# Second norm of all eight token blocks moved into the SSM phase, with a fifth x slot and two DMA queues for early block transposes

A Trainium2 kernel in Tile, reviewed for correctness before it was run.

## The reference

~~~python
import numpy as np
import jax
import jax.numpy as jnp
def _softmax(x, axis=-1):
    return jax.nn.softmax(x, axis=axis)
def _gelu(x):
    return jax.nn.gelu(x, approximate=True)
def _silu(x):
    return jax.nn.silu(x)
def _sigmoid(x):
    return jax.nn.sigmoid(x)
def _layernorm(x, axis=-1, eps=1e-05):
    m = jnp.mean(x, axis=axis, keepdims=True)
    v = jnp.var(x, axis=axis, keepdims=True)
    return (x - m) / jnp.sqrt(v + eps)
def _scatter_add(tgt, idx, src, axis=0):
    return tgt.at[idx].add(src)
def _segment_sum(src, seg, n):
    return jax.ops.segment_sum(src, seg, n)
kernel_name = 'mk_cond_seq_d1_seqx_r2_a9e13e'
def setup_inputs(seed: int=0):
    np.random.seed(seed)
    _w = jnp.asarray
    def _rec_inputs():
        import jax
        import jax.numpy as jnp
        _rk = jax.random.key(seed)
        x = 7.22e-05 + 1 * jax.random.normal(jax.random.fold_in(_rk, 1), (2, 2048, 512), jnp.float32)
        _lenS = 2048 - jax.random.randint(jax.random.fold_in(_rk, 7), (2,), 0, max(1, 2048 // 4) + 1, jnp.int32)
        _lenS2 = 2048 - jax.random.randint(jax.random.fold_in(_rk, 8), (2,), 0, max(1, 2048 // 4) + 1, jnp.int32)
        cond_1024 = 0.0061147 + 1.02565 * jax.random.normal(jax.random.fold_in(_rk, 11), (2, 512), jnp.float32)
        return (x, cond_1024)
    x, cond_1024 = _rec_inputs()
    def _L0_cond_setup():
        import jax, jax.numpy as jnp
        import numpy as np
        DIM = 512
        FF_MULT = 2
        EPS = 1e-06
        def _ln(x):
            mu = jnp.mean(x, axis=-1, keepdims=True)
            var = jnp.mean(jnp.square(x - mu), axis=-1, keepdims=True)
            return (x - mu) * jax.lax.rsqrt(var + EPS)
        key = jax.random.key(seed)
        ks = jax.random.split(key, 12)
        b, n, d = (4, 1024, DIM)
        h = FF_MULT * d
        s = lambda fan_in: 1.0 / np.sqrt(fan_in)
        return {'x': jax.random.normal(ks[0], (b, n, d), jnp.float32), 't': jax.random.normal(ks[1], (b, d), jnp.float32), 'ada_w': jax.random.normal(ks[2], (d, 6 * d), jnp.float32) * s(d), 'ada_b': jnp.zeros((6 * d,), jnp.float32), 'ssm_w1': jax.random.normal(ks[3], (d, d), jnp.float32) * s(d), 'ssm_b1': jnp.zeros((d,), jnp.float32), 'ssm_w2': jax.random.normal(ks[4], (d, d), jnp.float32) * s(d), 'ssm_b2': jnp.zeros((d,), jnp.float32), 'ff_w1': jax.random.normal(ks[5], (d, h), jnp.float32) * s(d), 'ff_b1': jnp.zeros((h,), jnp.float32), 'ff_w2': jax.random.normal(ks[6], (h, d), jnp.float32) * s(h), 'ff_b2': jnp.zeros((d,), jnp.float32)}
    _L0_cond_all = _L0_cond_setup()
    _L0_cond_in = {k: v for k, v in _L0_cond_all.items() if k in ('ada_w', 'ada_b', 'ssm_w1', 'ssm_b1', 'ssm_w2', 'ssm_b2', 'ff_w1', 'ff_b1', 'ff_w2', 'ff_b2')}
    del _L0_cond_all
    return {'x': x, 'cond_1024': cond_1024, 'L0_cond_ada_w': _L0_cond_in['ada_w'], 'L0_cond_ada_b': _L0_cond_in['ada_b'], 'L0_cond_ssm_w1': _L0_cond_in['ssm_w1'], 'L0_cond_ssm_b1': _L0_cond_in['ssm_b1'], 'L0_cond_ssm_w2': _L0_cond_in['ssm_w2'], 'L0_cond_ssm_b2': _L0_cond_in['ssm_b2'], 'L0_cond_ff_w1': _L0_cond_in['ff_w1'], 'L0_cond_ff_b1': _L0_cond_in['ff_b1'], 'L0_cond_ff_w2': _L0_cond_in['ff_w2'], 'L0_cond_ff_b2': _L0_cond_in['ff_b2']}
def reference(x, cond_1024, L0_cond_ada_w, L0_cond_ada_b, L0_cond_ssm_w1, L0_cond_ssm_b1, L0_cond_ssm_w2, L0_cond_ssm_b2, L0_cond_ff_w1, L0_cond_ff_b1, L0_cond_ff_w2, L0_cond_ff_b2):
    import jax
    import jax.numpy as jnp
    def _L0_cond_ref(x, t, ada_w, ada_b, ssm_w1, ssm_b1, ssm_w2, ssm_b2, ff_w1, ff_b1, ff_w2, ff_b2):
        import jax, jax.numpy as jnp
        import numpy as np
        DIM = 512
        FF_MULT = 2
        EPS = 1e-06
        def _ln(x):
            mu = jnp.mean(x, axis=-1, keepdims=True)
            var = jnp.mean(jnp.square(x - mu), axis=-1, keepdims=True)
            return (x - mu) * jax.lax.rsqrt(var + EPS)
        emb = jnp.dot(jax.nn.silu(t), ada_w) + ada_b
        shift_msa, scale_msa, gate_msa, shift_mlp, scale_mlp, gate_mlp = jnp.split(emb, 6, axis=-1)
        norm = _ln(x) * (1.0 + scale_msa[:, None]) + shift_msa[:, None]
        h = jax.nn.gelu(jnp.dot(norm, ssm_w1) + ssm_b1, approximate=False)
        ssm_out = jnp.dot(h, ssm_w2) + ssm_b2
        x = x + gate_msa[:, None] * ssm_out
        norm2 = _ln(x) * (1.0 + scale_mlp[:, None]) + shift_mlp[:, None]
        hf = jax.nn.gelu(jnp.dot(norm2, ff_w1) + ff_b1, approximate=True)
        ff_out = jnp.dot(hf, ff_w2) + ff_b2
        x = x + gate_mlp[:, None] * ff_out
        return x
    x = _L0_cond_ref(x, cond_1024, L0_cond_ada_w, L0_cond_ada_b, L0_cond_ssm_w1, L0_cond_ssm_b1, L0_cond_ssm_w2, L0_cond_ssm_b2, L0_cond_ff_w1, L0_cond_ff_b1, L0_cond_ff_w2, L0_cond_ff_b2)
    return x
_drawn_inputs = setup_inputs
def setup_inputs(seed=0):
    import zlib
    import numpy as np
    out = dict(_drawn_inputs(seed))
    spreads = {'L0_cond_ada_b': (0.0, 0.1),
     'L0_cond_ssm_b1': (0.0, 0.1),
     'L0_cond_ssm_b2': (0.0, 0.1),
     'L0_cond_ff_b1': (0.0, 0.1),
     'L0_cond_ff_b2': (0.0, 0.1)}
    factors = {}
    for name, (base, spread) in spreads.items():
        noise = np.random.default_rng([zlib.crc32(name.encode()), seed]).standard_normal(out[name].shape)
        drawn = base * np.exp(spread * noise) if base else spread * noise
        out[name] = jnp.asarray(drawn.astype(out[name].dtype))
    for name, factor in factors.items():
        out[name] = (out[name] * factor).astype(out[name].dtype)
    return out
~~~

## The kernel before

This version passed the check below.

Parts that the change does not touch are left out, as marked.

~~~python
from contextlib import ExitStack
import numpy as np
import concourse.bass as bass
import concourse.tile as tile
from concourse import mybir
from concourse._compat import with_exitstack
from concourse.masks import make_identity
F32 = mybir.dt.float32
AF = mybir.ActivationFunctionType
ALU = mybir.AluOpType
EPS = 1e-06
class Op:
    __slots__ = ("n", "engs", "fn", "cost", "lat", "shared", "size", "deps", "succ", "late", "on", "start", "end", "note", "ins")
class Plan:
    HOP = 70.0
    ISSUE, FLIGHT, LANDING, RATE = 640.0, 1300.0, 700.0, 330.0
    BULK, SOON = 1 << 17, 25000.0
    AHEAD = 2500.0
    def __init__(self, nc):
        self.nc = nc
        self.engines = {"p": nc.tensor, "v": nc.vector, "a": nc.scalar, "g": nc.gpsimd, "s": nc.sync}
        self.ops, self.wrote, self.read, self.known = [], {}, {}, {}
        self.stage = ""
    def cells(self, ap):
        name, space = ap.tensor.name, str(ap.space)
        if bass.MemoryType.PSUM in space:
            return (name,)
        key = (name, ap.offset, tuple(map(tuple, ap.ap)))
        if key in self.known:
            return self.known[key]
        dims = [tuple(d) for d in ap.ap]
        if bass.MemoryType.DRAM in space:
            first, unit, groups = ap.offset, 128, (0,)
# ... lines 34 to 39 left out
        for stride, count in dims:
            if stride and count > 1:
                at = (at[:, None] + stride * np.arange(count)[None, :]).ravel()
        found = tuple((name, g, int(c)) for c in np.unique(at // unit) for g in groups)
        self.known[key] = found
        return found
# ... lines 46 to 61 left out
        self.ops.append(op)
        return op
    def order(self):
        ops = self.ops
        for op in ops:
            if op.engs == "p":
                op.deps = {d for d in op.deps if ops[d].engs != "p"}
            for d in op.deps:
                ops[d].succ.append(op.n)
        t, due = 0.0, {}
        for op in ops:
            if op.engs == "p":
                due[op.n] = t
                t += op.cost["p"]
        for _ in range(2):
            for op in reversed(ops):
                late = due.get(op.n, 1e9)
                for s in op.succ:
                    late = min(late, ops[s].late - self.HOP - min(op.lat.values()) - op.size / self.RATE)
                op.late = late
            self.simulate()
            wait = self.anchor.start - due[self.anchor.n]
            due = {n: t + wait for n, t in due.items()}
        return sorted(ops, key=lambda op: (op.start, op.n))
    def simulate(self):
        ops, hop = self.ops, self.HOP
        left, ready = [len(op.deps) for op in ops], [0.0] * len(ops)
        free = dict.fromkeys("pvags", 0.0)
        self.lock, pipe = 0.0, dict.fromkeys("as", 0.0)
        tensor = [op for op in ops if op.engs == "p"]
        at, pools, found = 0, {e: [] for e in "vags"}, {}
        done = [False] * len(ops)
        def enter(op):
            if op.size > self.BULK and op.engs == "s" and op.late < 1e8:
                ready[op.n] = max(ready[op.n], op.late - self.SOON)
            for e in op.engs:
                if e != "p":
                    pools[e].append(op)
                    found.pop(e, None)
        def choose(e):
            pool = pools[e]
            if not pool:
                return None
            now = max(free[e], min(ready[op.n] for op in pool))
            can = [op for op in pool if ready[op.n] <= now]
            def rank(op):
                return op.late + (self.AHEAD if e == "v" and len(op.engs) > 1 else 0.0), op.n
            op = min(can, key=rank)
            if e in op.shared and self.lock > now:
                other = [o for o in can if e not in o.shared and now + o.cost[e] <= self.lock + 150]
                if other:
                    op = min(other, key=rank)
            end = now + op.cost[e]
            for u in pool:
                if now < ready[u.n] < end and u.late < min(end, op.late):
                    return (max(ready[u.n], self.lock if e in u.shared else 0.0), u)
            return (max(now, self.lock) if e in op.shared else now, op)
        for op in ops:
            if not op.deps:
                enter(op)
        count = len(ops)
        while count:
            best = None
            if at < len(tensor) and not left[tensor[at].n]:
                best = (max(free["p"], ready[tensor[at].n]), -1.0, "p", tensor[at])
            for e in "avgs":
                if e not in found:
                    found[e] = choose(e)
                c = found[e]
                if c and (best is None or (c[0], c[1].late) < best[:2]):
                    best = (c[0], c[1].late, e, c[1])
            start, _, e, op = best
            op.on, op.start = e, start
            free[e] = start + op.cost[e]
            if op.size:
                pipe[e] = max(start + self.FLIGHT, pipe[e]) + op.size / self.RATE
                op.end = pipe[e] + self.LANDING
            else:
                op.end = start + op.lat[e]
            if e in op.shared:
                self.lock = start + op.cost[e]
                found.clear()
            if e == "p":
                at += 1
            else:
                for x in op.engs:
                    pools[x].remove(op)
                    found.pop(x, None)
            count -= 1
            for s in op.succ:
                o = ops[s]
                gap = 0.0 if o.engs == e and not op.size else hop
                ready[s] = max(ready[s], op.end + gap)
                left[s] -= 1
                if not left[s] and o.engs != "p":
                    enter(o)
@with_exitstack
def kernel_body(
    ctx: ExitStack,
    tc: tile.TileContext,
    x: bass.AP,
    cond: bass.AP,
    ada_w: bass.AP,
    ada_b: bass.AP,
    w1: bass.AP,
    b1: bass.AP,
    w2: bass.AP,
    b2: bass.AP,
    fw1: bass.AP,
    fb1: bass.AP,
    fw2: bass.AP,
    fb2: bass.AP,
    out: bass.AP,
):
    nc = tc.nc
    P = 128
    B, N, D = x.shape
    H = fw1.shape[1]
    KD, KH = D // P, H // P
    C = 4
    TB = C * P
    HT = TB // 2
    NBLK = B * N // TB
    PER_B = N // TB
    G = 32
    SOON = (0, 1, 3, 5, 7)
    M = P // G
    W = 2 * P
    const = ctx.enter_context(tc.tile_pool(name="const", bufs=1))
    dram = ctx.enter_context(tc.tile_pool(name="dram", bufs=1, space=bass.MemoryType.DRAM))
    psum = ctx.enter_context(tc.tile_pool(name="psum", bufs=1, space=bass.MemoryType.PSUM))
    ctx.enter_context(tc.manual_schedule())
    plan = Plan(nc)
    x_blk = x.flatten_outer_dims().rearrange("(i p c) d -> i p c d", p=P, c=C)
    out_blk = out.flatten_outer_dims().rearrange("(i p c) d -> i p c d", p=P, c=C)
    def cols(ap):
        n = 1
        for d in ap.shape[1:]:
            n *= d
        return n
    def in_psum(*aps):
        return any(bass.MemoryType.PSUM in str(a.space) for a in aps)
    def tt(e, o, a, b, f):
        n, ps = cols(o), in_psum(a, b)
        cost = {"v": n / 0.96 + 70, "g": 2.12 * n + 145}
        plan.add(
            e,
            lambda E: E.tensor_tensor(o, a, b, f),
            [o],
            [a, b],
            cost,
            {"v": cost["v"] + 85, "g": cost["g"] + 45},
            "g" if ps else "vg",
        )
    def small(e, fn, o, ins, cost=None):
        cost = cost or {"v": 110, "g": 210}[e]
        plan.add(e, fn, [o], ins, {e: cost}, {e: cost + 75}, "g")
    def act(o, a, func, bias=0.0, scale=1.0):
        n = cols(o)
        ptrs = [p for p in (bias, scale) if not isinstance(p, float)]
        cost = n / 1.4 + (155, 215, 340)[len(ptrs)]
        plan.add(
            "a",
            lambda E: E.activation(o, a, func, bias=bias, scale=scale),
            [o],
            [a] + ptrs,
            {"a": cost},
            {"a": cost + 90},
        )
    def copy(o, a):
        cost = cols(o) / 1.4 + 150
        plan.add("a", lambda E: E.copy(o, a), [o], [a], {"a": cost}, {"a": cost + 60})
    def mm(o, lhsT, rhs, start, stop, at=None):
        n = cols(rhs)
        if at is None:
            cost = {128: 223.0, 256: 431.6, 512: 853.0}.get(n, 2 * (n / 1.2 + 3))
            kw = {}
        else:
            cost, kw = 68.0, {"tile_position": at}
        plan.add(
            "p",
            lambda E: E.matmul(o, lhsT, rhs, start=start, stop=stop, skip_group_check=True, **kw),
            [o],
            [lhsT, rhs],
            {"p": cost},
            {"p": cost + 165},
        )
    def turn_by_pe(o, a, identity, start, stop):
        plan.add(
            "p",
            lambda E: E.matmul(o, a, identity, start=start, stop=stop, is_transpose=True, skip_group_check=True),
            [o],
            [a, identity],
            {"p": 120.0},
            {"p": 290.0},
        )
    def dma(o, a, q="s"):
        size = max(cols(o.unsqueeze(0)), 1) * 4
        outs = [o] if o.tensor.name in scratch else []
        ins = [a] if a.tensor.name in scratch else []
        plan.add(q, lambda E: E.dma_start(out=o, in_=a), outs, ins, {q: plan.ISSUE}, {q: 2000.0}, size=size)
    def memset(o, value):
        cost = cols(o) * 0.5 + 150
        plan.add("g", lambda E: E.memset(o, value), [o], [], {"g": cost}, {"g": cost + 50}, "g")
    scratch = set()
    def region(name, kb):
        t = const.tile([P, kb * 256], F32, tag=name, name=name)
        scratch.add(t.tensor.name)
        return t
    def kept(name, *shape):
        t = const.tile([P, *shape], F32, tag=name, name=name)
        scratch.add(t.tensor.name)
        return t
    def far(name, *shape):
        t = dram.tile(list(shape), F32, tag=name, name=name)
        scratch.add(t.tensor.name)
        return t
    def kb(t, at, n):
        return t[:, at * 256 : (at + n) * 256]
    def cut(t, form, **sizes):
        return t.rearrange(form, **sizes)
    turned_r, ring_r, hidden_r = region("turned", 28), region("ring", 27), region("hidden", 32)
    near_r, far_r, rows_r = region("near", 27), region("far", 27), region("rows", 16)
    fw2_r = region("fw2", 43)
    banks = []
    for n in range(8):
        t = psum.tile([P, 2 * HT], F32, tag=f"bank{n}", name=f"bank{n}")
        scratch.add(t.tensor.name)
        banks.append(t)
    def pair(bank):
        return cut(banks[bank], "p (j t) -> p j t", j=2)
    x1_d = [far(f"x1_{i}", P, C, D) for i in range(NBLK)]
    turned_d = {i: far(f"turned_{i}", P, C, D) for i in SOON}
    fw1_d = far("fw1_parts", 7, P, 7, W)
    gates_d = {g: far(f"gates_{g}", B, D) for g in (2, 5)}
    slots = [kb(far_r, 16, 8), kb(ring_r, 14, 8), kb(rows_r, 0, 8), kb(rows_r, 8, 8)]
    xs = [cut(slots[i % 4], "p (c d) -> p c d", c=C) for i in range(NBLK)]
    turned = [cut(kb(turned_r, 8 * (i % 2), 8), "p (a r) -> p a r", a=C) for i in range(NBLK)]
    turned_s = [
        cut(kb(turned_r, 16 + 6 * (i % 2), 6), "p (s a k r) -> p s a k r", s=3, a=C, k=2) for i in range(NBLK)
    ]
    w1_t = cut(kb(ring_r, 0, 8), "p (k d) -> p k d", k=KD)
    w1_s = cut(kb(ring_r, 8, 6), "p (s k d) -> p s k d", s=3, k=2)
    w2_t = [cut(kb(near_r, at, 8), "p (k d) -> p k d", k=KD) for at in (0, 14)]
    w2_s = cut(kb(near_r, 8, 6), "p (s k d) -> p s k d", s=3, k=2)
    hA = [cut(kb(hidden_r, 8 * (i % 2), 8), "p (k t) -> p k t", k=KD) for i in range(NBLK)]
    hA_s = [cut(kb(hidden_r, 16 + 6 * (i % 2), 6), "p (s k t) -> p s k t", s=3, k=2) for i in range(NBLK)]
    blocks = [kb(far_r, 8 * n, 8) for n in range(2)]
    ada_t = [cut(kb(fw2_r, 8 * g, 8), "p (k n) -> p k n", k=KD) for g in range(5)]
    ada_t.append(ada_t[0])
    rows_t = fw2_r[:, 40 * 256 : 40 * 256 + P]
    picks = cut(kb(fw2_r, 41, 2), "p (m q) -> p m q", m=M)
    ident = kb(far_r, 24, 1)[:, :P]
    silu = cut(kb(far_r, 24, 1)[:, P:], "p (k g) -> p k g", k=KD)
    gate_b = {g: kb(hidden_r, 28, 1)[:, n * P : (n + 1) * P] for n, g in enumerate((2, 5))}
    gate_rows = {g: kb(hidden_r, 29, 1)[:, n * P : (n + 1) * P] for n, g in enumerate((2, 5))}
    gb2 = [kb(ring_r, 22, 2), kb(ring_r, 24, 2)]
    gate_sb = kb(near_r, 22, 2)
    gb5 = [kept(f"gb5_{b}", D) for b in range(B)]
    leaf_row = kept("leaf_row", 3, P)
    cols_t = kept("cols", 64)
    mods = {g: kept(f"mod_{g}", KD, B) for g in (0, 1, 3, 4)}
    half_t = kept("half", C)
    marks = [kept(f"marks_{n}", 60) for n in range(4)]
    R_COND, R_ADA = 0, B * KD
    R_B1 = R_ADA + ada_w.shape[1] // P
    R_FB1 = R_B1 + KD
    ROWS = R_FB1 + KH
    b1T, fb1T = cols_t[:, R_B1:R_FB1], cols_t[:, R_FB1:ROWS]
    def thirds(t):
        return [t[:, n] for n in range(3)]
    def first(q, s, e="vg", cuts=1):
        parts(e, s[0], q["21"], q["22"], ALU.add, cuts)
        parts(e, s[1], s[0], q["11"], ALU.subtract, cuts)
        parts(e, q["21"], q["11"], q["21"], ALU.subtract, cuts)
        parts(e, s[2], q["12"], s[1], ALU.subtract, cuts)
        return {"P1": q["11"], "P2": q["12"], "P3": s[2], "P4": q["22"], "P5": s[0], "P6": s[1], "P7": q["21"]}
    def second(q, s, e="vg", cuts=1):
        parts(e, s[0], q["12"], q["11"], ALU.subtract, cuts)
        parts(e, s[1], q["22"], s[0], ALU.subtract, cuts)
        parts(e, q["12"], q["22"], q["12"], ALU.subtract, cuts)
        parts(e, s[2], q["21"], s[1], ALU.subtract, cuts)
        return {"P1": q["11"], "P2": q["21"], "P3": q["22"], "P4": s[2], "P5": s[0], "P6": s[1], "P7": q["12"]}
    def parts(e, o, a, b, f, cuts):
        n = o.shape[1] // cuts
        for r in [slice(c * n, (c + 1) * n) for c in range(cuts)]:
            tt(e, o[:, r], a[:, r], b[:, r], f)
    CARRIED = ("P1", "P5", "P6", "P2", "P7", "P3", "P4")
    def load_x(i, pieces=1, xs=xs):
        for s in range(pieces):
            c = slice(s * C // pieces, (s + 1) * C // pieces)
            dma(xs[i][:, c], x_blk[i][:, c])
    def load_ada(g):
        dma(ada_t[g], ada_w[:, g * D : (g + 1) * D].rearrange("(k p) n -> p k n", p=P))
    def load_w(t, w, q="s"):
        dma(t, w.rearrange("(k p) n -> p k n", p=P), q)
    def load_row(t, row):
        dma(t, row.unsqueeze(0).to_broadcast([P, row.shape[-1]]))
    def rows_of(g, bank):
        plan.stage = f"rows {g}"
        pa = banks[bank]
        w = cut(ada_t[g], "p k (n m q) -> p k m n q", n=KD, q=G)
        for k in range(KD):
            for m in range(M):
                mm(pa[m * G : (m + 1) * G, :P], silu[:, k, :], w[:, k, m], k == 0, k == KD - 1, (0, m * G))
        return pa
    def modulation(g, bank):
        pa = rows_of(g, bank)
        o, a = pa[:, P : 2 * P], pa[:, :P]
        plan.add("v", lambda E: E.transpose(o, a), [o], [a], {"v": 210}, {"v": 290})
        src = cut(o, "p (n q) -> p n q", n=KD)[:, :, :B]
        bias = cols_t[:, R_ADA + g * KD : R_ADA + (g + 1) * KD].unsqueeze(2).to_broadcast([P, KD, B])
        small("v", lambda E: E.tensor_tensor(mods[g], src, bias, ALU.add), mods[g], [src, bias])
    def gate_rows_of(g, bank):
        pa = rows_of(g, bank)
        tt("v", gate_rows[g], pa[:, :P], gate_b[g], ALU.add)
        to = gates_d[g].rearrange("b (n m q) -> m b n q", n=KD, q=G)
        for m in range(M):
            dma(to[m], cut(gate_rows[g][m * G : m * G + B, :], "p (n q) -> p n q", n=KD))
    def first_gate(bank):
        for m in range(M):
            mm(cut(banks[bank], "p (n m q) -> p m n q", n=KD, q=G)[:, m], picks[:, m, :], gate_rows[2], True, True)
        return banks[bank]
    def gate(g, b, bank):
        if (g, b) == (2, 0):
            return first_gate(bank)
        load_row(gate_sb, gates_d[g][b])
        if bank is None:
            return gate_sb
        copy(banks[bank], gate_sb)
        return banks[bank]
    def gate_bias(t, g_ps, row):
        load_row(t, row)
        tt("v", t, g_ps, t, ALU.mult)
        tt("vg", t[:, D // 2 :], t[:, D // 2 :], t[:, : D // 2], ALU.subtract)
    norms = [0]
    def stats(xt):
        t = marks[norms[0] % 4]
        norms[0] += 1
        mv = cut(t[:, :8], "p (c two) -> p c two", c=C)
        for c in range(C):
            st, src, dst = t[:, 8 + 6 * c : 14 + 6 * c], xt[:, c, :], mv[:, c, :]
            plan.add("v", lambda E, st=st, src=src: E.bn_stats(st, src), [st], [src], {"v": 694}, {"v": 680})
            plan.add("v", lambda E, st=st, dst=dst: E.bn_aggr(dst, st), [dst], [st], {"v": 100}, {"v": 182})
        return t, mv
    def scales(t, mv, v="g"):
        ve, r, e, rstd, nmr = [t[:, 32 + C * n : 32 + C * (n + 1)] for n in range(5)]
        var, mean = mv[:, :, 1], mv[:, :, 0]
        small("g", lambda E: E.tensor_scalar(ve, var, 1.0, EPS, ALU.mult, ALU.add), ve, [var])
        small("g", lambda E: E.tensor_tensor(r, ve, half_t, ALU.pow), r, [ve, half_t], 1090)
        if v == "v":
            small(v, lambda E: E.tensor_tensor(e, r, ve, ALU.mult), e, [r, ve])
            small(v, lambda E: E.scalar_tensor_tensor(e, e, -0.5, r, ALU.mult, ALU.mult), e, [e, r])
            small(v, lambda E: E.scalar_tensor_tensor(rstd, e, 1.5, r, ALU.add, ALU.mult), rstd, [e, r])
            small(v, lambda E: E.scalar_tensor_tensor(nmr, mean, -1.0, rstd, ALU.mult, ALU.mult), nmr, [mean, rstd])
        else:
            small(v, lambda E: E.tensor_tensor(e, r, r, ALU.mult), e, [r])
            small(v, lambda E: E.tensor_tensor(e, e, ve, ALU.mult), e, [e, ve])
            small(v, lambda E: E.tensor_scalar(e, e, -0.5, 1.5, ALU.mult, ALU.add), e, [e])
            small(v, lambda E: E.tensor_tensor(rstd, r, e, ALU.mult), rstd, [r, e])
            small(v, lambda E: E.tensor_tensor(nmr, mean, rstd, ALU.mult), nmr, [mean, rstd])
            small(v, lambda E: E.tensor_scalar(nmr, nmr, -1.0, None, ALU.mult), nmr, [nmr])
# ... lines 424 to 460 left out
    def move(to, bl, queues="s"):
        for a in range(C):
            for m in range(C):
                dma(to[m * G : (m + 1) * G, a, :], bl[a * G : (a + 1) * G, m, :], queues[m % len(queues)])
    def norm1(i, queues="s"):
        plan.stage = f"norm1 {i}"
        load_x(i)
        move(turned[i], normed(xs[i], turned[i], next_blocks()), queues)
        for k in range(KD):
            modulate(turned[i], k, 0, i // PER_B)
        return norm1_sums(i)
    def norm2(i):
        plan.stage = f"norm2 {i}"
        bl = normed(xs[i], xs[i], next_blocks())
        for m in range(C):
            dma(turned_d[i][m * G : (m + 1) * G].rearrange("q a r -> a q r"), bl[:, m, :])
# ... lines 477 to 490 left out
    BANK = {"P1": "y", "P6": "y", "P7": "y", "P4": "y", "P2": "x", "P5": "v", "P3": "v"}
    PLAIN = ("P1", "P2", "P6", "P5", "P7", "P3", "P4")
# ... lines 493 to 532 left out
    def ssm2(i, ops, wops, order=CARRIED):
# ... lines 534 to 537 left out
        seed(b["v"], row, 1)
        xt, F = xs[i], D // 2
        q = {"P2": xt[:, 0:2, :F], "P6": xt[:, 0:2, F:], "P3": xt[:, 0:2, F:], "P4": xt[:, 2:4, :F]}
        q["P1"], q["P5"] = q["P2"], xt[:, 2:4, F:]
# ... lines 542 to 557 left out
    def quarters_of_second(w, K):
        lo, hi = w[:, : K // 2], w[:, K // 2 :]
        F = D // 2
# ... lines 561 to 574 left out
    OUTER = ("P1", "P2", "P6", "P7", "P4", "P3", "P5")
    def weight_fw1():
        plan.stage = "weight_fw1"
        t = cut(kb(fw2_r, 0, 16), "p (k h) -> p k h", k=KD)
        s = cut(kb(fw2_r, 16, 12), "p (s k h) -> p s k h", s=3, k=2)
        load_w(t, fw1)
        outer = first(outer_quarters(t), thirds(s), cuts=2)
        for n, p in enumerate(OUTER):
            w = outer[p]
            q = {f"{r + 1}{c + 1}": w[:, c, r * W : (r + 1) * W] for r in range(2) for c in range(2)}
            s_in = cut(kb(fw2_r, 28 + 3 * (n % 2), 3), "p (s h) -> p s h", s=3)
            first(q, thirds(s_in))
            first_four = cut(w, "p c (r h) -> p c r h", r=2)
            dma(fw1_d[n, :, :4].rearrange("p (c r) h -> p c r h", c=2), first_four)
            dma(fw1_d[n, :, 4:], s_in)
    fw2_t = cut(kb(fw2_r, 0, 16), "p (k d) -> p k d", k=KH)
    fw2_s = cut(kb(fw2_r, 16, 12), "p (s k d) -> p s k d", s=3, k=KH // 2)
    fw2_l = cut(kb(fw2_r, 28, 15), "p (a s k d) -> p a s k d", a=5, s=3, k=2)
    def fw2_operands(make):
        first_level = lambda q, s, **kw: second(q, s, **kw) if make else second_names(q, s)
        wops = first_level(quarters_of_second(fw2_t, KH), thirds(fw2_s), cuts=2)
        pair_t = cut(kb(fw2_r, 28, 6), "p (s k q d) -> p s k q d", s=3, k=2, q=2)
        def views(w):
            v = cut(w, "p (h k) (q e d) -> p h k q e d", h=2, e=2, d=P)
# ... lines 599 to 620 left out
    outer_s = cut(kb(turned_r, 16, 12), "p (s a r) -> p s a r", s=3, a=C)
    inner_s = [cut(kb(ring_r, 21 + 3 * n, 3), "p (s a r) -> p s a r", s=3, a=C) for n in range(2)]
    ring = [cut(kb(ring_r, 7 * n, 7), "p (f h) -> p f h", f=7) for n in range(3)]
    hC = cut(kb(hidden_r, 0, 32), "p (b n m t) -> p b n m t", b=2, n=2, m=4)
    x1_t = [cut(kb(rows_r, 8 * n, 8), "p (c d) -> p c d", c=C) for n in range(2)]
    sums_r = (near_r, far_r)
    Y_AT, X_AT, V_AT = (2, 0, 5, 1, 2, 0, 5), (3, 6), (4, 7)
    rounds = [0]
    def normed2(i):
        plan.stage = f"tokens {i}"
        t = turned2[i % 2]
        if i in SOON:
            dma(t, turned_d[i])
        else:
            dma(t, x1_d[i])
            move(t, normed(t, t, kb(far_r, 0, 8)))
        for k in range(KD):
            modulate(t, k, 3, i // PER_B)
    def tokens(s):
        plan.stage = f"tokens {s}"
        q = {}
        for n in range(2):
            i = 2 * s + n
            if i in SOON:
                normed2(i)
            q[f"1{n + 1}"], q[f"2{n + 1}"] = turned2[n][:, :, :W], turned2[n][:, :, W:]
        return second(q, thirds(outer_s), cuts=2)
    def ff1(s):
# ... lines 649 to 670 left out
        QUAD = {"P2": "11", "P5": "22", "P6": "12", "P7": "22", "P3": "12", "P4": "21"}
# ... lines 672 to 718 left out
    LEAVES = ("P1", "P2", "P6", "P5", "P7", "P3", "P4")
    LEAF_AT = {"P1": (0, 0), "P2": (0, 0), "P6": (0, 1), "P5": (1, 1), "P7": (1, 1), "P3": (0, 1), "P4": (1, 0)}
    Y_SEED, V_SEED = 2, 1
    ROOMS = {("P23", "y"): 0, ("P23", "x"): 3, ("P23", "v"): 4, ("P4", "y"): 5, ("P4", "x"): 6, ("P4", "v"): 7}
    def ff2(s, blk, wops, leaf_wops):
        plan.stage = f"ff2 {2 * s + blk}"
        i = 2 * s + blk
        last = i + 1 == NBLK
        xt, F = x1_t[blk], D // 2
        dma(xt, x1_d[i])
# ... lines 729 to 736 left out
        WL = 2 * P
# ... lines 738 to 761 left out
        X = cut(xt, "p (h t) (q e d) -> p h t q e d", h=2, q=2, e=2)
# ... lines 763 to 790 left out
            if a.shape != d.shape:
                a = a.unsqueeze(1).to_broadcast(list(d.shape))
            tt("v", d, a, d, ALU.add)
        plain("P1")
        add(xt[:, 0:2, :F], pair(Y_SEED))
        for r, f in enumerate(LEAVES):
            t, e = LEAF_AT[f]
            on = ("P4", "P7", "P2", "P3", "P5") if last and r == 6 else ("P2", "P3", "P5", "P4", "P7")
            done = {p: leaf(p, f) for p in on}
            if r == 0:
                copy(rooms["P23", "x"][:, :2], rooms["P23", "y"][:, :2])
                copy(rooms["P4", "x"][:, :2], rooms["P4", "y"][:, :2])
                copy(rooms["P4", "x"][:, 2], seeded[:, 0])
                started.update({("P23", "x"), ("P4", "x")})
                plain("P6")
                continue
            dests = {
                "P3": (X[:, 0, t, :, e, :], rooms["P23", BANK[f]][:, :2, :]),
                "P5": (X[:, :, t, 1, e, :], done["P5"]),
                "P4": (X[:, 1, t, 0, e, :], done["P4"]),
                "P7": (X[:, 1, t, :, e, :], done["P7"]),
            }
            for p in on:
                if p in dests:
                    add(*dests[p])
            if r == 1:
                add(xt[:, 0:2, F:], pair(Y_SEED))
            if r == 2:
                d = cut(xt[:, 2:4, :], "p t (q d) -> p t q d", q=2)
                tt("v", d, pair(Y_SEED).unsqueeze(2).to_broadcast([P, 2, 2, F]), d, ALU.add)
            if last and r >= 4:
                for row_t in (t, 2 + t):
                    if f == "P3":
                        dma(out_blk[i][:, row_t, :], xt[:, row_t, :])
                    else:
                        cs = slice(e * P, (e + 1) * P)
                        dma(
                            out_blk[i][:, row_t].rearrange("p (q d) -> p q d", q=2)[:, :, cs],
                            cut(xt[:, row_t], "p (q d) -> p q d", q=2)[:, :, cs],
                        )
        if not last:
            for h in range(2):
                dma(out_blk[i][:, 2 * h : 2 * h + 2], xt[:, 2 * h : 2 * h + 2])
    def small_loads():
        for r0, r1, src in (
            (R_COND, R_ADA, cond.rearrange("b (k p) -> (b k) p", p=P)),
            (R_ADA, R_B1, ada_b.rearrange("(k p) -> k p", p=P)),
            (R_B1, R_FB1, b1.rearrange("(k p) -> k p", p=P)),
            (R_FB1, ROWS, fb1.rearrange("(k p) -> k p", p=P)),
        ):
            dma(rows_t[r0:r1, :], src, "a")
    def load_gate_b(g):
        for m in range(M):
            row = ada_b[g * D : (g + 1) * D].rearrange("(n m q) -> m n q", n=KD, q=G)[m]
            dma(
                cut(gate_b[g][m * G : m * G + B, :], "p (n q) -> p n q", n=KD),
                row.unsqueeze(0).to_broadcast([B, KD, G]),
            )
    small_loads()
    plan.add("g", lambda E: make_identity(nc, ident), [ident], [], {"g": 700}, {"g": 800}, "g")
    load_x(0, 2)
    load_ada(0)
    load_ada(1)
    load_w(w1_t, w1)
    load_ada(2)
    memset(half_t, -0.5)
    memset(silu, 0.0)
    act(marks[0][:, 52:56], half_t, AF.Silu)
    for g in (2, 5):
        memset(gate_b[g], 0.0)
    memset(leaf_row, 0.0)
    def warm(on, width):
        for bank in on:
            mm(
                cut(banks[bank], "p (c q) -> p c q", c=C)[:, :width],
                ident,
                ident.unsqueeze(1).to_broadcast([P, width, P]),
                True,
                True,
            )
    warm((0, 3, 4, 6), C)
    turn_by_pe(banks[1][:, :ROWS], rows_t[:ROWS, :], ident[:ROWS, :ROWS], True, True)
    warm((6,), C)
    warm((7,), 1)
    t0, mv0 = stats(xs[0])
    plan.add("v", lambda E: E.tensor_copy(cols_t[:, :ROWS], banks[1][:, :ROWS]), [cols_t[:, :ROWS]], [banks[1][:, :ROWS]], {"v": 130}, {"v": 200})
    act(
        cut(silu[:, :, :B], "p k b -> p b k"),
        cut(cols_t[:, R_COND:R_ADA], "p (b k) -> p b k", b=B),
        AF.Silu,
    )
    for g in (1, 4):
        rows_g = cols_t[:, R_ADA + g * KD : R_ADA + (g + 1) * KD]
        small("v", lambda E, r=rows_g: E.tensor_scalar(r, r, 1.0, None, ALU.add), rows_g, [rows_g])
    pick = cut(ident, "p (m q) -> p m q", q=G)[:, :, :1].to_broadcast([P, M, P])
    plan.add("v", lambda E: E.tensor_copy(picks, pick), [picks], [ident], {"v": 560}, {"v": 640})
    rstd0, nmr0 = scales(t0, mv0, "v")
    w1q = {"11": w1_t[:, :2, : D // 2], "12": w1_t[:, 2:, : D // 2], "21": w1_t[:, :2, D // 2 :], "22": w1_t[:, 2:, D // 2 :]}
    modulation(0, 1)
    warm((7,) * 3, 2)
    xn = cut(blocks[1], "p (c d) -> p c d", c=C)
    for c in range(C):
        normal(xn, xs[0], c, rstd0, nmr0, "av"[c % 2])
    modulation(1, 2)
    for k in range(KD):
        bank = (5, 7, 1, 2)[k]
        for c in range(C):
            turn_by_pe(banks[bank][:, c * P : (c + 1) * P], xn[:, c, k * P : (k + 1) * P], ident, c == 0, c == C - 1)
        o = turned[0][:, :, k * P : (k + 1) * P].rearrange("p a (c q) -> p a c q", c=C)
        a = cut(banks[bank], "p (c a q) -> p a c q", c=C, a=C)
        shift, scale = mods[0][:, k, :1], mods[1][:, k, :1]
        if k % 2:
            plan.add(
                "v",
                lambda E, o=o, a=a, scale=scale, shift=shift: E.tensor_scalar(o, a, scale, shift, ALU.mult, ALU.add),
                [o],
                [a, scale, shift],
                {"v": 600},
                {"v": 690},
            )
        else:
            act(o, a, AF.Identity, shift, scale)
    w1_ops = first(w1q, thirds(w1_s), "g")
    tok = {0: norm1_sums(0)}
    load_gate_b(2)
    tok[1] = norm1(1)
    anchor = len(plan.ops)
    hid = {0: ssm1(0, tok[0], w1_ops)}
    plan.anchor = plan.ops[anchor]
    gate_rows_of(2, 1)
    w2_ops = weight2(0, 2)
    load_ada(3)
    load_ada(4)
    load_gate_b(5)
    modulation(3, 1)
    tok[2] = norm1(2)
    ssm2(0, hid[0], w2_ops, PLAIN)
    norm2(0)
    load_ada(5)
    modulation(4, 2)
    hid[1] = ssm1(1, tok[1], w1_ops)
    tok[3] = norm1(3)
    gate_rows_of(5, 1)
    hid[2] = ssm1(2, tok[2], w1_ops)
    weight_fw1()
    ff = weight_fw2(0, 2)
    for i in range(1, NBLK):
        if i + 3 < NBLK:
            tok[i + 3] = norm1(i + 3)
        ssm2(i, hid[i], w2_ops)
        if i in SOON:
            norm2(i)
        if i + 1 == PER_B:
            w2_ops = weight2(1, 1)
        if i + 2 < NBLK:
            hid[i + 2] = ssm1(i + 2, tok[i + 2], w1_ops)
    for s in range(NBLK // 2):
        if 2 * s == PER_B:
            ff = weight_fw2(1, None)
        ff1(s)
        if 2 * s + 2 < NBLK and 2 * s + 2 not in SOON:
            normed2(2 * s + 2)
        for blk in range(2):
            ff2(s, blk, *ff)
    for op in plan.order():
        op.fn(plan.engines[op.on])
    kernel_body.plan = plan
_INS = [
    "x",
    "cond_1024",
    "L0_cond_ada_w",
    "L0_cond_ada_b",
    "L0_cond_ssm_w1",
    "L0_cond_ssm_b1",
    "L0_cond_ssm_w2",
    "L0_cond_ssm_b2",
    "L0_cond_ff_w1",
    "L0_cond_ff_b1",
    "L0_cond_ff_w2",
    "L0_cond_ff_b2",
]
_OUTS = [((2, 2048, 512), "float32")]
def kernel(**inputs):
    import numpy as _np
    import concourse.bacc as _bacc
    import concourse.tile as _tile
    from concourse import mybir as _mybir
    from concourse.bass_utils import run_bass_kernel_spmd as _run
    nc = _bacc.Bacc("TRN2", target_bir_lowering=False, num_devices=1)
    arrays, args = {}, []
    for name in _INS:
        a = _np.ascontiguousarray(inputs[name])
        arrays[f"in_{name}_dram"] = a
        args.append(
            nc.dram_tensor(
                f"in_{name}_dram", a.shape, _mybir.dt.from_np(a.dtype), kind="ExternalInput"
            ).ap()
        )
    for i, (shape, dtype) in enumerate(_OUTS):
        dt = _mybir.dt.from_np(_np.dtype(dtype))
        args.append(nc.dram_tensor(f"out_{i}_dram", shape, dt, kind="ExternalOutput").ap())
    with _tile.TileContext(nc) as tc:
        kernel_body(tc, *args)
    r = _run(nc, [arrays], core_ids=[0])
    got = tuple(r.results[0][f"out_{i}_dram"] for i in range(len(_OUTS)))
    return got[0]
~~~

## The change

The second layernorm of every token block, including its transposed store to DRAM, now runs right after that block's SSM output. The FF phase then loads tokens that are already normalised. A fifth 8 KB slot for x, placed in the upper part of the `fw2` region, lets the next block load while an older one is still being normalised. The transposing DMAs of blocks 1 and 2 are issued alternately from the sync and scalar queues to shorten the start-up.

~~~diff
--- before.py
+++ after.py
@@ -183,9 +183,9 @@
     HT = TB // 2
     NBLK = B * N // TB
     PER_B = N // TB
     G = 32
-    SOON = (0, 1, 3, 5, 7)
+    SOON = tuple(range(NBLK))
     M = P // G
     W = 2 * P
     const = ctx.enter_context(tc.tile_pool(name="const", bufs=1))
     dram = ctx.enter_context(tc.tile_pool(name="dram", bufs=1, space=bass.MemoryType.DRAM))
@@ -293,10 +293,10 @@
     x1_d = [far(f"x1_{i}", P, C, D) for i in range(NBLK)]
     turned_d = {i: far(f"turned_{i}", P, C, D) for i in SOON}
     fw1_d = far("fw1_parts", 7, P, 7, W)
     gates_d = {g: far(f"gates_{g}", B, D) for g in (2, 5)}
-    slots = [kb(far_r, 16, 8), kb(ring_r, 14, 8), kb(rows_r, 0, 8), kb(rows_r, 8, 8)]
-    xs = [cut(slots[i % 4], "p (c d) -> p c d", c=C) for i in range(NBLK)]
+    slots = [kb(far_r, 16, 8), kb(ring_r, 14, 8), kb(rows_r, 0, 8), kb(rows_r, 8, 8), kb(fw2_r, 34, 8)]
+    xs = [cut(slots[i % 5], "p (c d) -> p c d", c=C) for i in range(NBLK)]
     turned = [cut(kb(turned_r, 8 * (i % 2), 8), "p (a r) -> p a r", a=C) for i in range(NBLK)]
     turned_s = [
         cut(kb(turned_r, 16 + 6 * (i % 2), 6), "p (s a k r) -> p s a k r", s=3, a=C, k=2) for i in range(NBLK)
     ]
@@ -912,9 +912,9 @@
             act(o, a, AF.Identity, shift, scale)
     w1_ops = first(w1q, thirds(w1_s), "g")
     tok = {0: norm1_sums(0)}
     load_gate_b(2)
-    tok[1] = norm1(1)
+    tok[1] = norm1(1, "sa")
     anchor = len(plan.ops)
     hid = {0: ssm1(0, tok[0], w1_ops)}
     plan.anchor = plan.ops[anchor]
     gate_rows_of(2, 1)
@@ -922,9 +922,9 @@
     load_ada(3)
     load_ada(4)
     load_gate_b(5)
     modulation(3, 1)
-    tok[2] = norm1(2)
+    tok[2] = norm1(2, "sa")
     ssm2(0, hid[0], w2_ops, PLAIN)
     norm2(0)
     load_ada(5)
     modulation(4, 2)
~~~

## The check

The check is the build for the chip, then a run in the instruction-level simulator with its race detector on. The run must end, and the outputs must be finite and agree with the reference within bounds. The ways it can end:

A. it passes
B. a data race: two accesses to the same memory (SBUF, PSUM or DRAM) that nothing orders, a PSUM bank conflict among them
C. a semaphore race: a wait that different increments can meet, or an increment or clear that is not ordered with a wait and can change what the wait sees
D. deadlock or hang: instructions wait on each other for ever, whether the build finds the cycle, the simulator stops, or the run times out
E. NaN or inf turns up in an output or on the way
F. wrong values: finite, but they differ from the reference by more than the check allows
G. a read of memory that was never written or still holds another tile's data, or an access out of bounds
H. the build refuses the kernel: no space, an operand or instruction that the hardware rules do not allow, or a check of the builder such as low-precision accumulation
I. the chip stops the program with an error

## The review, before the run

**How ordering works.** `Plan` derives dependencies from the order of `plan.add` calls, per memory cell. It then emits in simulated start order, which is a topological order, and Tile adds the semaphores. Reusing a region therefore cannot create a race or a cycle. It can, however, destroy a value silently if the reuse is traced between that value's writer and its reader. That is the thing to hunt for.

**The new slot (highest risk).**
- `kb(fw2_r, 34, 8)` covers KB 34 to 42 of `fw2_r`. With `slots[i % 5]` and NBLK = 8, only block 4 uses it.
- Early tenants are `ada_t[4]` (32–40), `rows_t` (40–40.5) and `picks` (41–43). `modulation(4, 2)`, the start-up row transpose and `first_gate` inside `weight2(0, 2)` are all traced before block 4, so these are safe.
- `weight_fw1` uses 0–16, 16–28 and `28 + 3 * (n % 2)` up to 34. It does not overlap.
- `fw2_l = cut(kb(fw2_r, 28, 15), ... a=5, s=3, k=2)` covers 28–43. `pair_t` takes 28–34, the place of leaves 0 and 1. Leaves 2, 3 and 4 lie at 34–37, 37–40 and 40–43. The slot covers leaves 2 and 3 fully and two thirds of leaf 4.

**Trace order.** `ff = weight_fw2(0, 2)` comes before the loop. Trip i = 1 then calls `tok[4] = norm1(4)`, whose `load_x(4)` writes 34–42. `ssm2(4)` adds into that slot, and `norm2(4)` normalises it in place through `normed(xs[i], xs[i], ...)`.

`ff2(0, ...)` through `ff2(1, ...)` then read the leaf operands through `*ff`. Nothing visible rebuilds them until `weight_fw2(1, None)` at s = 2.

If `weight_fw2(0, 2)` builds the leaf sums when it returns `leaf_wops`, the batch-0 FF2 products take x data as weights. P4, P5 and P7 are the likely owners of leaves 2–4. The planner sees the load as a later write and the matmuls as reads of that write, so everything is ordered. The values would be finite and grossly wrong for blocks 0–3.

The body that builds the leaves is left out. The `make` argument of `fw2_operands` leaves some room for deferred construction, but no visible call defers it.

**Other slot reuse.** Blocks 5, 6 and 7 reuse the slots of blocks 0, 1 and 2. `norm1(5)` is traced at i = 2, `norm1(6)` at i = 3 and `norm1(7)` at i = 4, each after `norm2` of the earlier owner. Safe.

**SOON for all blocks.**
- `turned_d` now has eight DRAM tiles, and each is written by `norm2(i)` before `normed2(i)` reads it.
- The branch `2 * s + 2 not in SOON` never fires; `tokens(s)` calls `normed2` for both of its blocks instead. No block is skipped or normalised twice.
- `x1_d` was already used by blocks outside SOON, so its store does not depend on `norm2`. The in-place normalisation waits for that store, because `dma` records scratch inputs.
- `blocks` rotates among more users, but every reuse of it and of `marks` is traced in order.

**Queues "sa".** `queues[m % len(queues)]` gives "s" or "a". `small_loads` already issues on "a", and `pipe` has both keys. The Trainium skill's "DMA: Bandwidth & Descriptors" says DMAs from different issuers share the same engines and need completion waits. Tile supplies those waits, and each piece writes a disjoint `to[m * G : (m + 1) * G, a, :]`.

**Space, shapes, numerics.** Region sizes are unchanged. The slot ends at 42 of 43 KB and has the same form as the others. PSUM banks, accumulation flags and dtypes are untouched.

**Least trusted place:** the fifth slot against `fw2_l`, given that `weight_fw2(0, 2)` is traced before `norm1(4)`.

Chances: A 31%, B 2%, C 1%, D 2%, E 1%, F 60%, G 1%, H 1%, I 1%.

Forecast: F.

## The result

The version gave wrong values.

~~~text
output 0 (2, 2048, 512): relative error 3.847e+01 (under 2e-2 is asked for); farthest at (0, 1920, 456): -584.25390625 for 0.1675845980644226
~~~

## The repair

A later version passed the same check. Against the failing version:

~~~diff
--- before.py
+++ after.py
@@ -927,40 +927,40 @@
     ssm2(0, hid[0], w2_ops, PLAIN)
     norm2(0)
     load_ada(5)
     modulation(4, 2)
     hid[1] = ssm1(1, tok[1], w1_ops)
     tok[3] = norm1(3)
     gate_rows_of(5, 1)
     hid[2] = ssm1(2, tok[2], w1_ops)
     weight_fw1()
-    ff = weight_fw2(0, 2)
     for i in range(1, NBLK):
         if i + 3 < NBLK:
             tok[i + 3] = norm1(i + 3)
         ssm2(i, hid[i], w2_ops)
         if i in SOON:
             norm2(i)
+        if i == 4:
+            ff = weight_fw2(0, 1)
         if i + 1 == PER_B:
             w2_ops = weight2(1, 1)
         if i + 2 < NBLK:
             hid[i + 2] = ssm1(i + 2, tok[i + 2], w1_ops)
     for s in range(NBLK // 2):
         if 2 * s == PER_B:
             ff = weight_fw2(1, None)
         ff1(s)
         if 2 * s + 2 < NBLK and 2 * s + 2 not in SOON:
             normed2(2 * s + 2)
         for blk in range(2):
             ff2(s, blk, *ff)
     for op in plan.order():
         op.fn(plan.engines[op.on])
-    kernel_body.plan = plan
 _INS = [
     "x",
     "cond_1024",
     "L0_cond_ada_w",
     "L0_cond_ada_b",
     "L0_cond_ssm_w1",
     "L0_cond_ssm_b1",
     "L0_cond_ssm_w2",
     "L0_cond_ssm_b2",
~~~

## Which parts matter

Each of these was run through the same check:

- only the part of the repair at lines 943 to 943 (from `if i + 1 == PER_B:`) of the failing version: passed the check
- only the part of the repair at lines 957 to 957 (from `kernel_body.plan = plan`) of the failing version: gave wrong values, as before

## Why

**The fault.** The change gives block 4 of x a new home inside the region that holds the FF2 weights:

`slots = [..., kb(fw2_r, 34, 8)]` with `xs = [cut(slots[i % 5], ...) for i in range(NBLK)]`

With NBLK = 8, only i = 4 has `i % 5 == 4`. Its tile is KB 34 to 42 of `fw2_r`. In the version before, block 4 used `slots[0]`, which lies in `far_r`.

The inner FF2 operands are in the same place. `fw2_l = cut(kb(fw2_r, 28, 15), "p (a s k d) -> p a s k d", a=5, ...)` is five leaves of 3 KB, from 28 to 43. The slot covers leaves 34–37 and 37–40 fully, and 40–42 of the leaf at 40–43.

**Order of events in the failing version.**
1. `ff = weight_fw2(0, 2)` is traced before the loop and prepares the batch-0 operands.
2. On trip i = 1, `tok[i + 3] = norm1(i + 3)` is `norm1(4)`, whose `load_x(4)` writes KB 34–42. On trip i = 4, `ssm2` accumulates into that tile and `norm2(4)` calls `normed(xs[i], xs[i], ...)` on it.
3. In the FF loop, s = 0 and s = 1 call `ff2(s, blk, *ff)`. Their leaf operands in 34–42 now hold block 4's token data.
4. At s = 2, `weight_fw2(1, None)` makes the operands again, so batch 1 should escape.

`Plan` derives dependencies from the order of the `plan.add` calls. It took the load as a legitimate later write, and the matmuls as readers of the last writer. Every access was ordered, so the result was wrong values and not a race.

**The message.** The worst element is (0, 1920, 456), in batch 0. Token 1920 lies in block 3 (1920 / 512 = 3.75), one of the four blocks that use the spoilt operands. `ff_w2` is drawn with scale 1/sqrt(1024), about 0.03, while token data is of order 1. Operands tens of times too large fit a relative error of 38.47, though this is only an order of magnitude.

**The repair.** The insertion after `norm2(i)` removes the fault:

`if i == 4: ff = weight_fw2(0, 1)`

By then block 4's slot is dead: its SSM output and norm2 have been traced, and no later block uses `slots[4]`. The leaves are written after the last token use and stay intact until FF2. Applied alone, with the early `weight_fw2(0, 2)` still in place, this insertion passed. It is a real cure, because the operands are rebuilt after the data that overwrote them is no longer needed.

**What has nothing to do with it.** Deleting `kernel_body.plan = plan` alone gave wrong values as before. Deleting the early `ff = weight_fw2(0, 2)` is not needed, since the passing part keeps that call; it only saves a useless first build. That deletion alone is not run, and by the code it would leave `ff` unset at s = 0. The other parts of the change, `SOON = tuple(range(NBLK))`, `norm1(1, "sa")` and `norm1(2, "sa")`, remain in the repaired version and are cleared. The fifth slot remains too, but it is one half of the conflict: it does no harm there because the operands are built after its last use.

**Not settled.** The lines that place the leaves are left out, so it is not shown which outer product owns each spoilt leaf. Nor is it shown whether bank 1 in place of bank 2 matters; that was not run separately. The message gives only the worst element, so the extent of the damage and the health of batch 1 are inferred. Putting block 4 in a slot outside `fw2_r` that holds no other live value during its use should also work by the code.

## On a chip

Yes: a chip would most likely compute the same wrong numbers without any error, because the overwrite and the later matmul reads are properly ordered on one address range. This rests on the code and the simulator's result; no run on a chip is shown.

## The review in hindsight

The review was right, in cause and letter. The deciding step was to list the KB ranges of every tenant of `fw2_r` and set them against trace order: "Leaves 2, 3 and 4 lie at 34–37, 37–40 and 40–43", with `weight_fw2(0, 2)` traced before `norm1(4)` and nothing visible rebuilding the operands before s = 2. It also foresaw that the planner would order everything, so the result would be finite and wrong in blocks 0–3. The reported element is in block 3.

One detail stays unproved: "P4, P5 and P7 are the likely owners of leaves 2–4" agrees with the five products in `("P2", "P3", "P5", "P4", "P7")` in `ff2`, but the lines that place the leaves are left out, and the forecast did not need it. The doubt over deferred construction was fairly stated, as the body was left out. The rebuild that passed closes it.

## What to carry to other kernels

When a change places a new buffer inside a shared region, list every tenant with its byte range and the trace interval from its first write to its last read, including operands prepared early for a much later phase. A scheduler that derives dependencies from trace order will order an overwrite correctly and say nothing, so the race detector does not catch a live value being replaced. If the new tenant is short-lived, building the long-lived value after the tenant's last use can remove that conflict, as the passing part here did; check as well that nothing else writes those bytes before the value's last read.
